# Splitting the first table's conversion into pieces, starting one turn of the second batch tile early, and shortening the last tile's MLP tail across Vector and Scalar engines

A Trainium2 kernel in raw Bass, reviewed for correctness before it was run.

## The reference

~~~python
import numpy as np
import jax
import jax.numpy as jnp
def _softmax(x, axis=-1):
    return jax.nn.softmax(x, axis=axis)
def _gelu(x):
    return jax.nn.gelu(x, approximate=True)
def _silu(x):
    return jax.nn.silu(x)
def _sigmoid(x):
    return jax.nn.sigmoid(x)
def _layernorm(x, axis=-1, eps=1e-05):
    m = jnp.mean(x, axis=axis, keepdims=True)
    v = jnp.var(x, axis=axis, keepdims=True)
    return (x - m) / jnp.sqrt(v + eps)
def _scatter_add(tgt, idx, src, axis=0):
    return tgt.at[idx].add(src)
def _segment_sum(src, seg, n):
    return jax.ops.segment_sum(src, seg, n)
kernel_name = 'mk_dlrm_tower_d1_rec_r8_c4a987'
def setup_inputs(seed: int=0):
    np.random.seed(seed)
    _w = jnp.asarray
    def _rec_inputs():
        import jax
        import jax.numpy as jnp
        _tk = jax.random.key(seed)
        ids = jnp.stack([jax.random.randint(jax.random.fold_in(_tk, 200 + f), (512,), 0, v, jnp.int32) for f, v in enumerate([1000, 1000, 1250, 12500, 1250, 12500, 125000, 1250, 1250, 12500, 1000, 1000, 1250, 12500, 12500, 12500, 12500, 1000, 1000, 12500, 1000, 1000, 1000, 1250, 1000, 1250])], axis=1)
        tbl_0 = 0.05 * jax.random.normal(jax.random.fold_in(_tk, 500 + 0), (1000, 128), jnp.float32)
        tbl_1 = 0.05 * jax.random.normal(jax.random.fold_in(_tk, 500 + 1), (1000, 128), jnp.float32)
        tbl_2 = 0.05 * jax.random.normal(jax.random.fold_in(_tk, 500 + 2), (1250, 128), jnp.float32)
        tbl_3 = 0.05 * jax.random.normal(jax.random.fold_in(_tk, 500 + 3), (12500, 128), jnp.float32)
        tbl_4 = 0.05 * jax.random.normal(jax.random.fold_in(_tk, 500 + 4), (1250, 128), jnp.float32)
        tbl_5 = 0.05 * jax.random.normal(jax.random.fold_in(_tk, 500 + 5), (12500, 128), jnp.float32)
        tbl_6 = 0.05 * jax.random.normal(jax.random.fold_in(_tk, 500 + 6), (125000, 128), jnp.float32)
        tbl_7 = 0.05 * jax.random.normal(jax.random.fold_in(_tk, 500 + 7), (1250, 128), jnp.float32)
        tbl_8 = 0.05 * jax.random.normal(jax.random.fold_in(_tk, 500 + 8), (1250, 128), jnp.float32)
        tbl_9 = 0.05 * jax.random.normal(jax.random.fold_in(_tk, 500 + 9), (12500, 128), jnp.float32)
        tbl_10 = 0.05 * jax.random.normal(jax.random.fold_in(_tk, 500 + 10), (1000, 128), jnp.float32)
        tbl_11 = 0.05 * jax.random.normal(jax.random.fold_in(_tk, 500 + 11), (1000, 128), jnp.float32)
        tbl_12 = 0.05 * jax.random.normal(jax.random.fold_in(_tk, 500 + 12), (1250, 128), jnp.float32)
        tbl_13 = 0.05 * jax.random.normal(jax.random.fold_in(_tk, 500 + 13), (12500, 128), jnp.float32)
        tbl_14 = 0.05 * jax.random.normal(jax.random.fold_in(_tk, 500 + 14), (12500, 128), jnp.float32)
        tbl_15 = 0.05 * jax.random.normal(jax.random.fold_in(_tk, 500 + 15), (12500, 128), jnp.float32)
        tbl_16 = 0.05 * jax.random.normal(jax.random.fold_in(_tk, 500 + 16), (12500, 128), jnp.float32)
        tbl_17 = 0.05 * jax.random.normal(jax.random.fold_in(_tk, 500 + 17), (1000, 128), jnp.float32)
        tbl_18 = 0.05 * jax.random.normal(jax.random.fold_in(_tk, 500 + 18), (1000, 128), jnp.float32)
        tbl_19 = 0.05 * jax.random.normal(jax.random.fold_in(_tk, 500 + 19), (12500, 128), jnp.float32)
        tbl_20 = 0.05 * jax.random.normal(jax.random.fold_in(_tk, 500 + 20), (1000, 128), jnp.float32)
        tbl_21 = 0.05 * jax.random.normal(jax.random.fold_in(_tk, 500 + 21), (1000, 128), jnp.float32)
        tbl_22 = 0.05 * jax.random.normal(jax.random.fold_in(_tk, 500 + 22), (1000, 128), jnp.float32)
        tbl_23 = 0.05 * jax.random.normal(jax.random.fold_in(_tk, 500 + 23), (1250, 128), jnp.float32)
        tbl_24 = 0.05 * jax.random.normal(jax.random.fold_in(_tk, 500 + 24), (1000, 128), jnp.float32)
        tbl_25 = 0.05 * jax.random.normal(jax.random.fold_in(_tk, 500 + 25), (1250, 128), jnp.float32)
        _rk = jax.random.fold_in(_tk, 7)
        r_dense_x = -0.000514642 + 1.00011 * jax.random.normal(jax.random.fold_in(_rk, 101), (512, 128), jnp.float32)
        W_top1 = 0.0456912 * jax.random.normal(jax.random.fold_in(_tk, 801), (479, 512), jnp.float32)
        W_top2 = 0.0441942 * jax.random.normal(jax.random.fold_in(_tk, 802), (512, 256), jnp.float32)
        W_top3 = 0.0625 * jax.random.normal(jax.random.fold_in(_tk, 803), (256, 1), jnp.float32)
        b_top1 = jnp.zeros((512,), jnp.float32)
        b_top2 = jnp.zeros((256,), jnp.float32)
        return (r_dense_x, ids, tbl_0, tbl_1, tbl_2, tbl_3, tbl_4, tbl_5, tbl_6, tbl_7, tbl_8, tbl_9, tbl_10, tbl_11, tbl_12, tbl_13, tbl_14, tbl_15, tbl_16, tbl_17, tbl_18, tbl_19, tbl_20, tbl_21, tbl_22, tbl_23, tbl_24, tbl_25, W_top1, b_top1, W_top2, b_top2, W_top3)
    r_dense_x, ids, tbl_0, tbl_1, tbl_2, tbl_3, tbl_4, tbl_5, tbl_6, tbl_7, tbl_8, tbl_9, tbl_10, tbl_11, tbl_12, tbl_13, tbl_14, tbl_15, tbl_16, tbl_17, tbl_18, tbl_19, tbl_20, tbl_21, tbl_22, tbl_23, tbl_24, tbl_25, W_top1, b_top1, W_top2, b_top2, W_top3 = _rec_inputs()
    def _L0_rec_setup():
        import jax, jax.numpy as jnp
        import numpy as np
        F = 26
        D = 128
        B = 2048
        _TRIU_I, _TRIU_J = np.triu_indices(F + 1, k=1)
        _TRIU_I = jnp.asarray(_TRIU_I)
        _TRIU_J = jnp.asarray(_TRIU_J)
        key = jax.random.key(seed)
        k1, k2 = jax.random.split(key)
        sparse_x = jax.random.normal(k1, (B, F, D), dtype=jnp.float32)
        dense_x = jax.random.normal(k2, (B, D), dtype=jnp.float32)
        return {'sparse_x': sparse_x, 'dense_x': dense_x}
    _L0_rec_all = _L0_rec_setup()
    _L0_rec_in = {k: v for k, v in _L0_rec_all.items() if k in ()}
    del _L0_rec_all
    return {'r_dense_x': r_dense_x, 'ids': ids, 'tbl_0': tbl_0, 'tbl_1': tbl_1, 'tbl_2': tbl_2, 'tbl_3': tbl_3, 'tbl_4': tbl_4, 'tbl_5': tbl_5, 'tbl_6': tbl_6, 'tbl_7': tbl_7, 'tbl_8': tbl_8, 'tbl_9': tbl_9, 'tbl_10': tbl_10, 'tbl_11': tbl_11, 'tbl_12': tbl_12, 'tbl_13': tbl_13, 'tbl_14': tbl_14, 'tbl_15': tbl_15, 'tbl_16': tbl_16, 'tbl_17': tbl_17, 'tbl_18': tbl_18, 'tbl_19': tbl_19, 'tbl_20': tbl_20, 'tbl_21': tbl_21, 'tbl_22': tbl_22, 'tbl_23': tbl_23, 'tbl_24': tbl_24, 'tbl_25': tbl_25, 'W_top1': W_top1, 'b_top1': b_top1, 'W_top2': W_top2, 'b_top2': b_top2, 'W_top3': W_top3}
def reference(r_dense_x, ids, tbl_0, tbl_1, tbl_2, tbl_3, tbl_4, tbl_5, tbl_6, tbl_7, tbl_8, tbl_9, tbl_10, tbl_11, tbl_12, tbl_13, tbl_14, tbl_15, tbl_16, tbl_17, tbl_18, tbl_19, tbl_20, tbl_21, tbl_22, tbl_23, tbl_24, tbl_25, W_top1, b_top1, W_top2, b_top2, W_top3):
    import jax
    import jax.numpy as jnp
    def _L0_rec_ref(sparse_x, dense_x):
        import jax, jax.numpy as jnp
        import numpy as np
        F = 26
        D = 128
        B = 2048
        _TRIU_I, _TRIU_J = np.triu_indices(F + 1, k=1)
        _TRIU_I = jnp.asarray(_TRIU_I)
        _TRIU_J = jnp.asarray(_TRIU_J)
        combined = jnp.concatenate([sparse_x, dense_x[:, None, :]], axis=1)
        interact = jnp.einsum('bfd,bgd->bfg', combined, combined)
        return interact[:, _TRIU_I, _TRIU_J]
    e = jnp.stack([tbl_0[ids[:, 0]], tbl_1[ids[:, 1]], tbl_2[ids[:, 2]], tbl_3[ids[:, 3]], tbl_4[ids[:, 4]], tbl_5[ids[:, 5]], tbl_6[ids[:, 6]], tbl_7[ids[:, 7]], tbl_8[ids[:, 8]], tbl_9[ids[:, 9]], tbl_10[ids[:, 10]], tbl_11[ids[:, 11]], tbl_12[ids[:, 12]], tbl_13[ids[:, 13]], tbl_14[ids[:, 14]], tbl_15[ids[:, 15]], tbl_16[ids[:, 16]], tbl_17[ids[:, 17]], tbl_18[ids[:, 18]], tbl_19[ids[:, 19]], tbl_20[ids[:, 20]], tbl_21[ids[:, 21]], tbl_22[ids[:, 22]], tbl_23[ids[:, 23]], tbl_24[ids[:, 24]], tbl_25[ids[:, 25]]], axis=1)
    z = _L0_rec_ref(e, r_dense_x)
    z = z.reshape(z.shape[0], -1)
    h = jnp.concatenate([z, r_dense_x], axis=1)
    h = jnp.maximum(h @ W_top1 + b_top1, 0.0)
    h = jnp.maximum(h @ W_top2 + b_top2, 0.0)
    y = h @ W_top3
    return y
_drawn_inputs = setup_inputs
def setup_inputs(seed=0):
    import zlib
    import numpy as np
    out = dict(_drawn_inputs(seed))
    spreads = {'b_top1': (0.0, 0.1), 'b_top2': (0.0, 0.1)}
    factors = {}
    for name, (base, spread) in spreads.items():
        noise = np.random.default_rng([zlib.crc32(name.encode()), seed]).standard_normal(out[name].shape)
        drawn = base * np.exp(spread * noise) if base else spread * noise
        out[name] = jnp.asarray(drawn.astype(out[name].dtype))
    for name, factor in factors.items():
        out[name] = (out[name] * factor).astype(out[name].dtype)
    return out
~~~

## The kernel before

This version passed the check below.

~~~python
import concourse.bass as bass
from concourse import mybir
from contextlib import ExitStack
P = 128
LOOKUPS = 7
def dlrm_tower(nc, ids, dense, tables, w1, b1, w2, b2, w3, out):
    fp32 = mybir.dt.float32
    fp32r = mybir.dt.float32r
    fp16 = mybir.dt.float16
    i32 = mybir.dt.int32
    ALU = mybir.AluOpType
    ACT = mybir.ActivationFunctionType
    batch, n_tables = ids.shape
    depth = dense.shape[1]
    assert depth == P
    tiles = batch // P
    feats = n_tables + 1
    hid1, hid2 = w2.shape
    n1, n2 = hid1 // P, hid2 // P
    QUAD = 32
    QUADS = P // QUAD
    cols = feats - 1
    share = [cols // QUADS + (q < cols % QUADS) for q in range(QUADS)]
    first = [sum(share[:q]) for q in range(QUADS)]
    n_z = max(share)
    z_rows = [QUAD * sum(s > c for s in share) for c in range(n_z)]
    def pair(i, g):
        return i * (2 * feats - i - 1) // 2 + g - i - 1
    n_pairs = feats * (feats - 1) // 2
    sizes = [table.shape[0] for table in tables]
    looked = sorted(sorted(range(n_tables), key=lambda f: sizes[f])[:LOOKUPS])
    assert max(sizes[f] for f in looked) <= 2048
    whole = [sizes[f] // P for f in looked]
    rest = [sizes[f] % P for f in looked]
    assert all(rest)
    chunks = [w + 1 for w in whole]
    max_chunks = max(chunks)
    widths = sorted(set(whole))
    RING = 8
    ROWS = 3
    PARTS = 3
    last_chunk = [sum(chunks[:k + 1]) - 1 for k in range(LOOKUPS)]
    gathered = [f for f in range(n_tables) if f not in looked]
    PER = 4
    order = [n_tables] + gathered
    lots = [order[k:k + PER] for k in range(0, len(order), PER)]
    n_lots = len(lots)
    HALF = 16
    HALVES = QUAD // HALF
    assert HALF * cols <= 512
    ctx = ExitStack()
    with ctx:
        def sb(name, shape, dt=fp32):
            return ctx.enter_context(nc.sbuf_tensor(name, shape, dt))
        def pb(name, shape):
            return ctx.enter_context(nc.psum_tensor(name, shape, fp32))
        def sem(name):
            return ctx.enter_context(nc.semaphore(name))
        idx = sb("idx", [P, tiles, n_tables], i32)
        ids16 = sb("ids16", [P, tiles, n_tables], fp16)
        ident16 = sb("ident16", [P, P], fp16)
        table_rows = sb("table_rows", [P, ROWS, max_chunks, depth])
        table_hi = sb("table_hi", [P, PARTS, max_chunks, depth], fp32r)
        table_lo = sb("table_lo", [P, PARTS, max_chunks, depth], fp32r)
        row_of = [sb(f"row_of_{w}", [P, w]) for w in widths]
        minus_row = [sb(f"minus_row_{w}", [P, 1]) for w in widths]
        square = sb("square", [P, batch])
        one = sb("one", [P, 1])
        id_rows = sb("id_rows", [P, 2, batch])
        hot = sb("hot", [P, RING, batch], fp32r)
        rows = sb("rows", [P, tiles, len(order), depth])
        ident = sb("ident", [P, P])
        zero = sb("zero", [P, hid1])
        T = sb("T", [P, batch, feats])
        Z = sb("Z", [P, n_z, batch])
        W1z = sb("W1z", [P, n_z, hid1])
        W1x = sb("W1x", [P, hid1])
        W2 = sb("W2", [P, n1, hid2])
        n_small = n1 + n2 + n2
        small_rows = sb("small_rows", [n_small, P])
        small = sb("small", [P, n_small])
        B1 = small[:, 0:n1]
        B2 = small[:, n1:n1 + n2]
        W3 = small[:, n1 + n2:n_small]
        H1 = sb("H1", [P, n1, P])
        H2 = sb("H2", [P, n2, P])
        y = sb("y", [1, batch])
        pT = [pb(f"pT{i}", [P, PER * P]) for i in range(2)]
        pZ = [pb(f"pZ{i}", [P, HALVES, 512]) for i in range(2)]
        pH1 = pb("pH1", [P, n1 // 2, P])
        pH2 = pb("pH2", [P, n2 + 1, P])
        pY = pH2[0:1, n2, :]
        idx_in = sem("idx_in")
        dense_in = sem("dense_in")
        table_in = [sem(f"table_in_{i}") for i in range(ROWS)]
        ids16_made = sem("ids16_made")
        ids_spread = sem("ids_spread")
        ids_kept = sem("ids_kept")
        hi_made = sem("hi_made")
        lo_made = sem("lo_made")
        hot_made = sem("hot_made")
        squared = sem("squared")
        rest_hot_made = sem("rest_hot_made")
        one_set = sem("one_set")
        hot_used = sem("hot_used")
        looked_kept = sem("looked_kept")
        small_in = sem("small_in")
        small_turned = sem("small_turned")
        small_kept = sem("small_kept")
        w1_in = sem("w1_in")
        w2_in = sem("w2_in")
        rows_in = [[sem(f"rows_in_{t}_{m}") for m in range(n_lots)] for t in range(tiles)]
        ident_set = sem("ident_set")
        ident16_set = sem("ident16_set")
        row_of_set = sem("row_of_set")
        zero_set = sem("zero_set")
        pads_zero = sem("pads_zero")
        w1_zero = sem("w1_zero")
        lot_turned = sem("lot_turned")
        lot_kept_v = sem("lot_kept_v")
        lot_kept_a = sem("lot_kept_a")
        products = sem("products")
        spread_v = sem("spread_v")
        spread_a = sem("spread_a")
        h1_sum = sem("h1_sum")
        h1_kept = sem("h1_kept")
        h2_sum = sem("h2_sum")
        h2_kept = sem("h2_kept")
        y_sum = sem("y_sum")
        y_kept = sem("y_kept")
        y_out = sem("y_out")
        UNITS = [range(0, n1 // 2), range(n1 // 2, n1)]
        def h1_psum(t, n):
            if n in UNITS[0]:
                return pH1[:, n, :]
            k = (n - UNITS[1][0]) * P
            return pZ[(t + 1) % 2][:, HALVES - 1, k:k + P]
        def lot_number(t, m):
            return t * n_lots + m
        def by_act(t, m):
            return t == 0 or m in (0, n_lots - 1)
        def wait_lot_kept(eng, t, m):
            before = [(u, k) for u in range(t + 1) for k in range(n_lots) if (u, k) <= (t, m)]
            count = sum(by_act(u, k) == by_act(t, m) for u, k in before)
            eng.wait_ge(lot_kept_a if by_act(t, m) else lot_kept_v, count)
        def lot_copies(t, m):
            lot = lots[m]
            starts = [s for s, f in enumerate(lot) if s == 0 or f != lot[s - 1] + 1]
            for s0, s1 in zip(starts, starts[1:] + [len(lot)]):
                src = pT[lot_number(t, m) % 2][:, s0 * P:s1 * P].rearrange("d (f b) -> d f b", f=s1 - s0)
                dst = T[:, t * P:(t + 1) * P, lot[s0]:lot[s0] + s1 - s0].rearrange("d b f -> d f b")
                yield dst, src
        def spread_copies(t, h, quads):
            for j in quads:
                b0 = t * P + QUAD * j + HALF * h
                for q in range(QUADS):
                    i0, k = first[q], share[q]
                    src = pZ[t % 2][QUAD * j:QUAD * j + feats, h, 0:HALF * cols]
                    src = src.rearrange("g (s i) -> g s i", i=cols)[:, :, i0:i0 + k]
                    dst = Z[QUAD * q:QUAD * q + feats, 0:k, b0:b0 + HALF]
                    yield dst.rearrange("g i s -> g s i"), src
        LOT_LAG = 2
        LOTS = [range(0, 2), range(2, 3), range(3, n_lots)]
        QUADS_V = range(0, QUADS // 2)
        QUADS_A = range(QUADS // 2, QUADS)
        def load_table(k, queue):
            if k >= ROWS:
                queue.wait_ge(hi_made, k - ROWS + 1)
                queue.wait_ge(lo_made, k - ROWS + 1)
            table, w, n = tables[looked[k]], whole[k], whole[k] * P
            queue.dma_start(table_rows[:, k % ROWS, 0:w, :],
                            table[0:n, :].rearrange("(p c) d -> p c d", c=w)).then_inc(table_in[k % ROWS], 16)
            queue.dma_start(table_rows[0:rest[k], k % ROWS, w, :],
                            table[n:n + rest[k], :]).then_inc(table_in[k % ROWS], 16)
        block = ctx.enter_context(nc.Block())
        @block.sync
        def _(sp):
            sp.dma_start(idx[:, :, :], ids.rearrange("(t p) f -> p t f", p=P)).then_inc(idx_in, 16)
            def load_w1(i):
                q = max(q for q in range(QUADS) if first[q] <= i)
                sp.dma_start(W1z[QUAD * q + i + 1:QUAD * q + feats, i - first[q], :],
                             w1[pair(i, i + 1):pair(i, feats), :]).then_inc(w1_in, 16)
            sp.dma_start(small_rows[0:n1, :], b1.rearrange("(c p) -> c p", p=P)).then_inc(small_in, 16)
            sp.dma_start(small_rows[n1:n1 + n2, :], b2.rearrange("(c p) -> c p", p=P)).then_inc(small_in, 16)
            sp.dma_start(small_rows[n1 + n2:n_small, :],
                          w3.rearrange("(c p) o -> c (p o)", p=P)).then_inc(small_in, 16)
            for k in range(1, ROWS):
                load_table(k, sp)
            sp.dma_start(rows[:, :, 0, :], dense.rearrange("(t p) d -> p t d", p=P)).then_inc(dense_in, 16)
            load_table(ROWS, sp)
            sp.wait_ge(zero_set, 1)
            sp.dma_start(W1z[:, :, :], zero[:, :].unsqueeze(1).broadcast_to((P, n_z, hid1))).then_inc(w1_zero, 16)
            for q in range(QUADS):
                sp.dma_start(Z[QUAD * q + feats:QUAD * (q + 1), :, :],
                             zero[0:QUAD - feats, :].unsqueeze(1).broadcast_to((QUAD - feats, n_z, batch))
                             ).then_inc(pads_zero, 16)
            W1_LOT = 4
            for k in range(ROWS + 1, LOOKUPS):
                load_table(k, sp)
                sp.wait_ge(w1_zero, 16)
                for i in range(W1_LOT * (k - ROWS - 1), W1_LOT * (k - ROWS)):
                    load_w1(i)
            for i in range(W1_LOT * (LOOKUPS - ROWS - 1), cols):
                load_w1(i)
            sp.dma_start(W1x[:, :], w1[n_pairs:n_pairs + depth, :]).then_inc(w2_in, 16)
            sp.dma_start(W2[:, :, :], w2.rearrange("(c p) n -> p c n", p=P)).then_inc(w2_in, 16)
            sp.wait_ge(y_kept, tiles)
            sp.dma_start(out.rearrange("b o -> o b"), y[:, :]).then_inc(y_out, 16)
            sp.wait_ge(y_out, 16)
        @block.gpsimd
        def _(pool):
            nc.gpsimd.memset(ident[:, :], 0.0).then_inc(ident_set, 1)
            pool.wait_ge(ident_set, 1)
            nc.gpsimd.affine_select(out=ident[:, :], in_=ident[:, :], compare_op=ALU.not_equal, fill=1.0,
                                    base=0, pattern=[[-1, P]], channel_multiplier=1).then_inc(ident_set, 1)
            for w, of, minus in zip(widths, row_of, minus_row):
                nc.gpsimd.iota(of[:, :], pattern=[[1, w]], base=0, channel_multiplier=w,
                               allow_small_or_imprecise_dtypes=True).then_inc(row_of_set, 1)
                nc.gpsimd.iota(minus[:, :], pattern=[[1, 1]], base=-w * P, channel_multiplier=-1,
                               allow_small_or_imprecise_dtypes=True).then_inc(row_of_set, 1)
            pool.wait_ge(idx_in, 16)
            for t in range(tiles):
                for m in range(n_lots):
                    for f in lots[m]:
                        if f < n_tables:
                            pool.indirect_dma_start(
                                out=rows[:, t, order.index(f), :], out_offset=None, in_=tables[f],
                                in_offset=bass.IndirectOffsetOnAxis(ap=idx[:, t, f:f + 1], axis=0),
                            ).then_inc(rows_in[t][m], 16)
        @block.vector
        def _(dve):
            nc.vector.memset(zero[:, :], 0.0).then_inc(zero_set, 1)
            nc.vector.memset(one[:, :], 1.0).then_inc(one_set, 1)
            dve.wait_ge(idx_in, 16)
            nc.vector.tensor_copy(ids16[:, :, :], idx[:, :, :]).then_inc(ids16_made, 1)
            dve.wait_ge(ident_set, 2)
            nc.vector.tensor_copy(ident16[:, :], ident[:, :]).then_inc(ident16_set, 1)
            def make_lo(k):
                dve.wait_ge(hi_made, k + 1)
                if k >= PARTS:
                    dve.wait_ge(hot_used, last_chunk[k - PARTS] + 1)
                w, whole_rows, rest_rows = whole[k], table_rows[:, k % ROWS], table_rows[0:rest[k], k % ROWS]
                hi, lo = table_hi[:, k % PARTS], table_lo[:, k % PARTS]
                nc.vector.tensor_tensor(lo[:, 0:w, :], whole_rows[:, 0:w, :], hi[:, 0:w, :], ALU.subtract)
                nc.vector.tensor_tensor(lo[0:rest[k], w, :], rest_rows[:, w, :], hi[0:rest[k], w, :],
                                        ALU.subtract).then_inc(lo_made, 1)
            def make_hot(k, some):
                dve.wait_ge(ids_kept, k + 1)
                if k == 0:
                    dve.wait_ge(row_of_set, 2 * len(widths))
                of = row_of[widths.index(whole[k])]
                for c in some:
                    n = sum(chunks[:k]) + c
                    if n >= RING:
                        dve.wait_ge(hot_used, n - RING + 1)
                    nc.vector.tensor_scalar(hot[:, n % RING, :], id_rows[:, k % 2, :], of[:, c:c + 1], None,
                                            ALU.is_equal).then_inc(hot_made, 1)
            def keep_lot(t, m):
                if not by_act(t, m):
                    dve.wait_ge(lot_turned, lot_number(t, m) + 1)
                    for to, of in lot_copies(t, m):
                        last = nc.vector.tensor_copy(to, of)
                    last.then_inc(lot_kept_v, 1)
            def spread(t, h):
                dve.wait_ge(products, HALVES * t + h + 1)
                for to, of in spread_copies(t, h, QUADS_V):
                    last = nc.vector.tensor_copy(to, of)
                last.then_inc(spread_v, 1)
            def relu2(t):
                dve.wait_ge(h2_sum, t + 1)
                for n in range(n2):
                    last = nc.vector.tensor_scalar(H2[:, n, :], pH2[:, n, :], B2[:, n:n + 1], 0.0,
                                                   ALU.add, ALU.max)
                last.then_inc(h2_kept, 1)
            def keep_y(t):
                dve.wait_ge(y_sum, t + 1)
                nc.vector.tensor_copy(y[:, t * P:(t + 1) * P], pY).then_inc(y_kept, 1)
            for k in range(LOOKUPS):
                early = 2 if k == 0 else 0
                make_hot(k, range(early))
                make_lo(k)
                make_hot(k, range(early, whole[k]))
                if k == 1:
                    dve.wait_ge(small_turned, 1)
                    nc.vector.tensor_copy(small[:, :], pH2[:, 0, 0:n_small]).then_inc(small_kept, 1)
            for t in range(tiles):
                for h in range(HALVES):
                    spread(t, h)
                for part in range(len(LOTS)):
                    if t + 1 < tiles:
                        for m in LOTS[part]:
                            keep_lot(t + 1, m)
                    if part == 0 and t > 0:
                        relu2(t - 1)
                if t > 0:
                    keep_y(t - 1)
            relu2(tiles - 1)
            keep_y(tiles - 1)
        @block.scalar
        def _(act):
            load_table(0, act)
            def keep_ids(k):
                act.wait_ge(ids_spread, k + 1)
                if k >= 2:
                    act.wait_ge(hot_made, sum(whole[:k - 1]))
                nc.scalar.copy(id_rows[:, k % 2, :], pZ[1][:, k % 2, :]).then_inc(ids_kept, 1)
            def make_hi(k):
                act.wait_ge(table_in[k % ROWS], 32 * (k // ROWS + 1))
                if k >= PARTS:
                    act.wait_ge(hot_used, last_chunk[k - PARTS] + 1)
                w = whole[k]
                nc.scalar.copy(table_hi[:, k % PARTS, 0:w, :], table_rows[:, k % ROWS, 0:w, :])
                nc.scalar.copy(table_hi[0:rest[k], k % PARTS, w, :],
                               table_rows[0:rest[k], k % ROWS, w, :]).then_inc(hi_made, 1)
            def make_rest_hot(k):
                if k == 0:
                    act.wait_ge(row_of_set, 2 * len(widths))
                    act.wait_ge(one_set, 1)
                act.wait_ge(ids_kept, k + 1)
                nc.scalar.activation(square[:, :], id_rows[:, k % 2, :], ACT.Square,
                                     bias=minus_row[widths.index(whole[k])][:, :]).then_inc(squared, 1)
                n = last_chunk[k]
                if n >= RING:
                    act.wait_ge(hot_used, n - RING + 1)
                act.wait_ge(squared, k + 1)
                nc.scalar.activation(hot[:, n % RING, :], square[:, :], ACT.Relu,
                                     bias=one[:, :], scale=-2.0).then_inc(rest_hot_made, 1)
            def keep_looked(k):
                act.wait_ge(hot_used, last_chunk[k] + 1)
                nc.scalar.copy(T[:, :, looked[k]], pZ[0][:, k % 2, :]).then_inc(looked_kept, 1)
            def keep_lot(t, m):
                if by_act(t, m):
                    act.wait_ge(lot_turned, lot_number(t, m) + 1)
                    for to, of in lot_copies(t, m):
                        last = nc.scalar.copy(to, of)
                    last.then_inc(lot_kept_a, 1)
            def spread(t, h):
                act.wait_ge(products, HALVES * t + h + 1)
                for to, of in spread_copies(t, h, QUADS_A):
                    last = nc.scalar.copy(to, of)
                last.then_inc(spread_a, 1)
            def relu1(t, part):
                act.wait_ge(h1_sum, 2 * t + part + 1)
                if t == 0 and part == 0:
                    act.wait_ge(small_kept, 1)
                for n in UNITS[part]:
                    last = nc.scalar.activation(H1[:, n, :], h1_psum(t, n), ACT.Relu, bias=B1[:, n:n + 1])
                last.then_inc(h1_kept, 1)
            keep_ids(0)
            make_hi(0)
            make_rest_hot(0)
            keep_ids(1)
            make_hi(1)
            for k in range(LOOKUPS):
                if k + 2 < LOOKUPS:
                    make_hi(k + 2)
                keep_looked(k)
                if k + 1 < LOOKUPS:
                    make_rest_hot(k + 1)
                if k + 2 < LOOKUPS:
                    keep_ids(k + 2)
                if 0 <= k - LOT_LAG < n_lots:
                    keep_lot(0, k - LOT_LAG)
            for m in range(LOOKUPS - LOT_LAG, n_lots):
                keep_lot(0, m)
            for t in range(tiles):
                for h in range(HALVES):
                    spread(t, h)
                for part in range(len(LOTS)):
                    if t + 1 < tiles:
                        for m in LOTS[part]:
                            keep_lot(t + 1, m)
                    if part == 0:
                        relu1(t, 0)
                relu1(t, 1)
        @block.tensor
        def _(pe):
            def turn_small():
                pe.wait_ge(ident_set, 2)
                pe.wait_ge(small_in, 48)
                nc.tensor.transpose(pH2[:, 0, 0:n_small], small_rows[:, :],
                                    ident[0:n_small, 0:n_small]).then_inc(small_turned, 1)
            def spread_ids(k):
                if k == 0:
                    pe.wait_ge(ids16_made, 1)
                    pe.wait_ge(ident16_set, 1)
                if k >= 2:
                    pe.wait_ge(ids_kept, k - 1)
                f = looked[k]
                for t in range(tiles):
                    last = nc.tensor.matmul(pZ[1][:, k % 2, t * P:(t + 1) * P],
                                            ids16[:, t, f:f + 1].broadcast_to((P, P)), ident16[:, :],
                                            start=True, stop=True)
                last.then_inc(ids_spread, 1)
            def look_up(k):
                if k >= 2:
                    pe.wait_ge(looked_kept, k - 1)
                pe.wait_ge(lo_made, k + 1)
                for c in range(chunks[k]):
                    n = sum(chunks[:k]) + c
                    r = P if c < whole[k] else rest[k]
                    if c < whole[k]:
                        pe.wait_ge(hot_made, sum(whole[:k]) + c + 1)
                    else:
                        pe.wait_ge(rest_hot_made, k + 1)
                    nc.tensor.matmul(pZ[0][:, k % 2, :], table_hi[0:r, k % PARTS, c, :], hot[0:r, n % RING, :],
                                     start=c == 0, stop=False)
                    nc.tensor.matmul(pZ[0][:, k % 2, :], table_lo[0:r, k % PARTS, c, :], hot[0:r, n % RING, :],
                                     start=False, stop=c == whole[k]).then_inc(hot_used, 1)
            def turn_lot(t, m):
                n = lot_number(t, m)
                if n >= 2:
                    wait_lot_kept(pe, (n - 2) // n_lots, (n - 2) % n_lots)
                if n_tables in lots[m] and t == 0:
                    pe.wait_ge(ident_set, 2)
                    pe.wait_ge(dense_in, 16)
                pe.wait_ge(rows_in[t][m], 16 * sum(f < n_tables for f in lots[m]))
                for s, f in enumerate(lots[m]):
                    last = nc.tensor.transpose(pT[n % 2][:, s * P:(s + 1) * P],
                                               rows[:, t, order.index(f), :], ident[:, :])
                last.then_inc(lot_turned, 1)
            def interact(t):
                if t == 0:
                    pe.wait_ge(looked_kept, LOOKUPS)
                if t >= 2:
                    pe.wait_ge(spread_v, HALVES * (t - 1))
                    pe.wait_ge(spread_a, HALVES * (t - 1))
                wait_lot_kept(pe, t, n_lots - 2)
                wait_lot_kept(pe, t, n_lots - 1)
                for s in range(QUAD):
                    if s == HALF and t > 0:
                        pe.wait_ge(h1_kept, 2 * t)
                    for j in range(QUADS):
                        b = t * P + QUAD * j + s
                        c0 = (s % HALF) * cols
                        last = nc.tensor.matmul(
                            pZ[t % 2][QUAD * j:QUAD * j + feats, s // HALF, c0:c0 + cols],
                            T[:, b, :], T[:, b, 0:cols], start=True, stop=True)
                    if s % HALF == HALF - 1:
                        last.then_inc(products, 1)
            def layer1(t, n):
                if n == 0:
                    if t == 0:
                        pe.wait_ge(w1_in, 16 * cols)
                        pe.wait_ge(w2_in, 32)
                        pe.wait_ge(pads_zero, 16 * QUADS)
                    else:
                        pe.wait_ge(h1_kept, 2 * t)
                    pe.wait_ge(spread_v, HALVES * (t + 1))
                    pe.wait_ge(spread_a, HALVES * (t + 1))
                bs, ns = slice(t * P, (t + 1) * P), slice(n * P, (n + 1) * P)
                nc.tensor.matmul(h1_psum(t, n), W1x[:, ns], T[:, bs, feats - 1], start=True, stop=False)
                for c in range(n_z):
                    k = z_rows[c]
                    last = nc.tensor.matmul(h1_psum(t, n), W1z[0:k, c, ns], Z[0:k, c, bs],
                                            start=False, stop=c == n_z - 1)
                if n in (UNITS[0][-1], UNITS[1][-1]):
                    last.then_inc(h1_sum, 1)
            def layer2(t):
                if t == 0:
                    pe.wait_ge(small_kept, 1)
                else:
                    pe.wait_ge(y_kept, t)
                for n in range(n2):
                    for c in range(n1):
                        if n == 0 and c in (UNITS[0][0], UNITS[1][0]):
                            pe.wait_ge(h1_kept, 2 * t + 1 + (c in UNITS[1]))
                        last = nc.tensor.matmul(pH2[:, n, :], W2[:, c, n * P:(n + 1) * P], H1[:, c, :],
                                                start=c == 0, stop=c == n1 - 1)
                last.then_inc(h2_sum, 1)
            def layer3(t):
                pe.wait_ge(h2_kept, t + 1)
                for c in range(n2):
                    last = nc.tensor.matmul(pY, W3[:, c:c + 1], H2[:, c, :], start=c == 0, stop=c == n2 - 1)
                last.then_inc(y_sum, 1)
            spread_ids(0)
            turn_small()
            for k in range(LOOKUPS):
                if k + 1 < LOOKUPS:
                    spread_ids(k + 1)
                look_up(k)
                if 0 <= k - LOT_LAG < n_lots:
                    turn_lot(0, k - LOT_LAG)
            for m in range(LOOKUPS - LOT_LAG, n_lots):
                turn_lot(0, m)
            interact(0)
            def turn_lots(t, part):
                if t < tiles:
                    for m in LOTS[part]:
                        turn_lot(t, m)
            for t in range(tiles):
                turn_lots(t + 1, 0)
                if t > 0:
                    layer2(t - 1)
                for n in range(n1):
                    layer1(t, n)
                    if n in (1, 2):
                        turn_lots(t + 1, n)
                if t > 0:
                    layer3(t - 1)
                if t + 1 < tiles:
                    interact(t + 1)
            layer2(tiles - 1)
            layer3(tiles - 1)
def kernel(**inputs):
    import numpy as np
    import concourse.bacc as bacc
    from concourse import mybir as mb
    from concourse.bass_utils import run_bass_kernel_spmd
    nc = bacc.Bacc("TRN2", target_bir_lowering=False, num_devices=1)
    arrays, aps = {}, {}
    for name, value in inputs.items():
        a = np.ascontiguousarray(value)
        arrays[f"in_{name}"] = a
        aps[name] = nc.dram_tensor(f"in_{name}", a.shape, mb.dt.from_np(a.dtype), kind="ExternalInput").ap()
    batch, n_tables = inputs["ids"].shape
    out = nc.dram_tensor("out", (batch, 1), mb.dt.float32, kind="ExternalOutput").ap()
    dlrm_tower(nc, aps["ids"], aps["r_dense_x"], [aps[f"tbl_{f}"] for f in range(n_tables)],
               aps["W_top1"], aps["b_top1"], aps["W_top2"], aps["b_top2"], aps["W_top3"], out)
    result = run_bass_kernel_spmd(nc, [arrays], core_ids=[0])
    return result.results[0]["out"]
~~~

## The change

The change trims idle time at both ends of the kernel. At the start, table 0 is converted to its high and low parts in two pieces, so that the one-hot matmuls can begin after three chunks, and the first lot of tile 1 is turned before `interact(0)`. At the end, layer 2 of the last tile runs in step with the remaining layer 1 blocks, using separate PSUM banks. Its second half is rectified on the Scalar engine while the Vector engine takes the first half, and layer 3 takes each half as it becomes ready.

~~~diff
--- before.py
+++ after.py
@@ -38,8 +38,11 @@
     widths = sorted(set(whole))
     RING = 8
     ROWS = 3
     PARTS = 3
+    pieces = [[(0, w // 2), (w // 2, w)] if k == 0 else [(0, w)] for k, w in enumerate(whole)]
+    def pieces_made(k):
+        return sum(len(p) for p in pieces[:k + 1])
     last_chunk = [sum(chunks[:k + 1]) - 1 for k in range(LOOKUPS)]
     gathered = [f for f in range(n_tables) if f not in looked]
     PER = 4
     order = [n_tables] + gathered
@@ -130,12 +133,20 @@
         y_kept = sem("y_kept")
         y_out = sem("y_out")
         UNITS = [range(0, n1 // 2), range(n1 // 2, n1)]
         def h1_psum(t, n):
+            if t + 1 == tiles and n == n1 - 1:
+                return pZ[(t + 1) % 2][:, 0, 0:P]
             if n in UNITS[0]:
                 return pH1[:, n, :]
             k = (n - UNITS[1][0]) * P
             return pZ[(t + 1) % 2][:, HALVES - 1, k:k + P]
+        def relu1_parts(t):
+            return UNITS if t + 1 < tiles else [UNITS[0]] + [range(n, n + 1) for n in UNITS[1]]
+        def h2_psum(t, n):
+            return pH1[:, n - 1, :] if t + 1 == tiles and n > 0 else pH2[:, n, :]
+        def y_psum(t):
+            return pT[0][0:1, 0:P] if t + 1 == tiles else pY
         def lot_number(t, m):
             return t * n_lots + m
         def by_act(t, m):
             return t == 0 or m in (0, n_lots - 1)
@@ -160,14 +171,15 @@
                     dst = Z[QUAD * q:QUAD * q + feats, 0:k, b0:b0 + HALF]
                     yield dst.rearrange("g i s -> g s i"), src
         LOT_LAG = 2
         LOTS = [range(0, 2), range(2, 3), range(3, n_lots)]
+        AHEAD = 1
         QUADS_V = range(0, QUADS // 2)
         QUADS_A = range(QUADS // 2, QUADS)
         def load_table(k, queue):
             if k >= ROWS:
-                queue.wait_ge(hi_made, k - ROWS + 1)
-                queue.wait_ge(lo_made, k - ROWS + 1)
+                queue.wait_ge(hi_made, pieces_made(k - ROWS))
+                queue.wait_ge(lo_made, pieces_made(k - ROWS))
             table, w, n = tables[looked[k]], whole[k], whole[k] * P
             queue.dma_start(table_rows[:, k % ROWS, 0:w, :],
                             table[0:n, :].rearrange("(p c) d -> p c d", c=w)).then_inc(table_in[k % ROWS], 16)
             queue.dma_start(table_rows[0:rest[k], k % ROWS, w, :],
@@ -230,21 +242,25 @@
         @block.vector
         def _(dve):
             nc.vector.memset(zero[:, :], 0.0).then_inc(zero_set, 1)
             nc.vector.memset(one[:, :], 1.0).then_inc(one_set, 1)
+            dve.wait_ge(ident_set, 2)
+            nc.vector.tensor_copy(ident16[:, :], ident[:, :]).then_inc(ident16_set, 1)
             dve.wait_ge(idx_in, 16)
             nc.vector.tensor_copy(ids16[:, :, :], idx[:, :, :]).then_inc(ids16_made, 1)
-            dve.wait_ge(ident_set, 2)
-            nc.vector.tensor_copy(ident16[:, :], ident[:, :]).then_inc(ident16_set, 1)
-            def make_lo(k):
-                dve.wait_ge(hi_made, k + 1)
+            def make_lo(k, piece):
+                dve.wait_ge(hi_made, pieces_made(k - 1) + piece + 1)
                 if k >= PARTS:
                     dve.wait_ge(hot_used, last_chunk[k - PARTS] + 1)
-                w, whole_rows, rest_rows = whole[k], table_rows[:, k % ROWS], table_rows[0:rest[k], k % ROWS]
+                c0, c1 = pieces[k][piece]
                 hi, lo = table_hi[:, k % PARTS], table_lo[:, k % PARTS]
-                nc.vector.tensor_tensor(lo[:, 0:w, :], whole_rows[:, 0:w, :], hi[:, 0:w, :], ALU.subtract)
-                nc.vector.tensor_tensor(lo[0:rest[k], w, :], rest_rows[:, w, :], hi[0:rest[k], w, :],
-                                        ALU.subtract).then_inc(lo_made, 1)
+                done = nc.vector.tensor_tensor(lo[:, c0:c1, :], table_rows[:, k % ROWS, c0:c1, :],
+                                               hi[:, c0:c1, :], ALU.subtract)
+                if c1 == whole[k]:
+                    r = rest[k]
+                    done = nc.vector.tensor_tensor(lo[0:r, c1, :], table_rows[0:r, k % ROWS, c1, :],
+                                                   hi[0:r, c1, :], ALU.subtract)
+                done.then_inc(lo_made, 1)
             def make_hot(k, some):
                 dve.wait_ge(ids_kept, k + 1)
                 if k == 0:
                     dve.wait_ge(row_of_set, 2 * len(widths))
@@ -267,34 +283,42 @@
                     last = nc.vector.tensor_copy(to, of)
                 last.then_inc(spread_v, 1)
             def relu2(t):
                 dve.wait_ge(h2_sum, t + 1)
-                for n in range(n2):
-                    last = nc.vector.tensor_scalar(H2[:, n, :], pH2[:, n, :], B2[:, n:n + 1], 0.0,
+                for n in range(n2 if t + 1 < tiles else 1):
+                    last = nc.vector.tensor_scalar(H2[:, n, :], h2_psum(t, n), B2[:, n:n + 1], 0.0,
                                                    ALU.add, ALU.max)
                 last.then_inc(h2_kept, 1)
             def keep_y(t):
                 dve.wait_ge(y_sum, t + 1)
-                nc.vector.tensor_copy(y[:, t * P:(t + 1) * P], pY).then_inc(y_kept, 1)
+                nc.vector.tensor_copy(y[:, t * P:(t + 1) * P], y_psum(t)).then_inc(y_kept, 1)
             for k in range(LOOKUPS):
-                early = 2 if k == 0 else 0
-                make_hot(k, range(early))
-                make_lo(k)
-                make_hot(k, range(early, whole[k]))
+                if k == 0:
+                    make_hot(k, range(0, 2))
+                    make_lo(k, 0)
+                    make_hot(k, range(2, 3))
+                    make_lo(k, 1)
+                    make_hot(k, range(3, whole[k]))
+                else:
+                    make_lo(k, 0)
+                    make_hot(k, range(whole[k]))
                 if k == 1:
                     dve.wait_ge(small_turned, 1)
                     nc.vector.tensor_copy(small[:, :], pH2[:, 0, 0:n_small]).then_inc(small_kept, 1)
+            for m in range(AHEAD):
+                keep_lot(1, m)
             for t in range(tiles):
                 for h in range(HALVES):
                     spread(t, h)
                 for part in range(len(LOTS)):
                     if t + 1 < tiles:
                         for m in LOTS[part]:
-                            keep_lot(t + 1, m)
+                            if t > 0 or m >= AHEAD:
+                                keep_lot(t + 1, m)
                     if part == 0 and t > 0:
                         relu2(t - 1)
-                if t > 0:
-                    keep_y(t - 1)
+                    if part == 1 and t > 0:
+                        keep_y(t - 1)
             relu2(tiles - 1)
             keep_y(tiles - 1)
         @block.scalar
         def _(act):
@@ -307,12 +331,14 @@
             def make_hi(k):
                 act.wait_ge(table_in[k % ROWS], 32 * (k // ROWS + 1))
                 if k >= PARTS:
                     act.wait_ge(hot_used, last_chunk[k - PARTS] + 1)
-                w = whole[k]
-                nc.scalar.copy(table_hi[:, k % PARTS, 0:w, :], table_rows[:, k % ROWS, 0:w, :])
-                nc.scalar.copy(table_hi[0:rest[k], k % PARTS, w, :],
-                               table_rows[0:rest[k], k % ROWS, w, :]).then_inc(hi_made, 1)
+                for c0, c1 in pieces[k]:
+                    done = nc.scalar.copy(table_hi[:, k % PARTS, c0:c1, :], table_rows[:, k % ROWS, c0:c1, :])
+                    if c1 == whole[k]:
+                        done = nc.scalar.copy(table_hi[0:rest[k], k % PARTS, c1, :],
+                                              table_rows[0:rest[k], k % ROWS, c1, :])
+                    done.then_inc(hi_made, 1)
             def make_rest_hot(k):
                 if k == 0:
                     act.wait_ge(row_of_set, 2 * len(widths))
                     act.wait_ge(one_set, 1)
@@ -339,12 +365,12 @@
                 for to, of in spread_copies(t, h, QUADS_A):
                     last = nc.scalar.copy(to, of)
                 last.then_inc(spread_a, 1)
             def relu1(t, part):
-                act.wait_ge(h1_sum, 2 * t + part + 1)
+                act.wait_ge(h1_sum, len(UNITS) * t + part + 1)
                 if t == 0 and part == 0:
                     act.wait_ge(small_kept, 1)
-                for n in UNITS[part]:
+                for n in relu1_parts(t)[part]:
                     last = nc.scalar.activation(H1[:, n, :], h1_psum(t, n), ACT.Relu, bias=B1[:, n:n + 1])
                 last.then_inc(h1_kept, 1)
             keep_ids(0)
             make_hi(0)
@@ -362,18 +388,26 @@
                 if 0 <= k - LOT_LAG < n_lots:
                     keep_lot(0, k - LOT_LAG)
             for m in range(LOOKUPS - LOT_LAG, n_lots):
                 keep_lot(0, m)
+            for m in range(AHEAD):
+                keep_lot(1, m)
             for t in range(tiles):
                 for h in range(HALVES):
                     spread(t, h)
                 for part in range(len(LOTS)):
                     if t + 1 < tiles:
                         for m in LOTS[part]:
-                            keep_lot(t + 1, m)
+                            if t > 0 or m >= AHEAD:
+                                keep_lot(t + 1, m)
                     if part == 0:
                         relu1(t, 0)
-                relu1(t, 1)
+                for part in range(1, len(relu1_parts(t))):
+                    relu1(t, part)
+            act.wait_ge(h2_sum, tiles + n2 - 1)
+            for n in range(1, n2):
+                last = nc.scalar.activation(H2[:, n, :], h2_psum(tiles - 1, n), ACT.Relu, bias=B2[:, n:n + 1])
+            last.then_inc(h2_kept, 1)
         @block.tensor
         def _(pe):
             def turn_small():
                 pe.wait_ge(ident_set, 2)
@@ -394,10 +428,12 @@
                 last.then_inc(ids_spread, 1)
             def look_up(k):
                 if k >= 2:
                     pe.wait_ge(looked_kept, k - 1)
-                pe.wait_ge(lo_made, k + 1)
                 for c in range(chunks[k]):
+                    for piece, (c0, c1) in enumerate(pieces[k]):
+                        if c == c0:
+                            pe.wait_ge(lo_made, pieces_made(k - 1) + piece + 1)
                     n = sum(chunks[:k]) + c
                     r = P if c < whole[k] else rest[k]
                     if c < whole[k]:
                         pe.wait_ge(hot_made, sum(whole[:k]) + c + 1)
@@ -453,26 +489,32 @@
                 for c in range(n_z):
                     k = z_rows[c]
                     last = nc.tensor.matmul(h1_psum(t, n), W1z[0:k, c, ns], Z[0:k, c, bs],
                                             start=False, stop=c == n_z - 1)
-                if n in (UNITS[0][-1], UNITS[1][-1]):
+                if n in [part[-1] for part in relu1_parts(t)]:
                     last.then_inc(h1_sum, 1)
-            def layer2(t):
-                if t == 0:
-                    pe.wait_ge(small_kept, 1)
-                else:
-                    pe.wait_ge(y_kept, t)
-                for n in range(n2):
-                    for c in range(n1):
-                        if n == 0 and c in (UNITS[0][0], UNITS[1][0]):
-                            pe.wait_ge(h1_kept, 2 * t + 1 + (c in UNITS[1]))
-                        last = nc.tensor.matmul(pH2[:, n, :], W2[:, c, n * P:(n + 1) * P], H1[:, c, :],
-                                                start=c == 0, stop=c == n1 - 1)
-                last.then_inc(h2_sum, 1)
+            def layer2(t, some):
+                if 0 in some:
+                    if t == 0:
+                        pe.wait_ge(small_kept, 1)
+                    else:
+                        pe.wait_ge(y_kept, t)
+                steps = [(n, c) for n in range(n2) for c in some]
+                if t + 1 == tiles:
+                    steps = [(n, c) for c in some for n in range(n2)]
+                for n, c in steps:
+                    for part, units in enumerate(relu1_parts(t)):
+                        if n == 0 and c == units[0]:
+                            pe.wait_ge(h1_kept, len(UNITS) * t + part + 1)
+                    last = nc.tensor.matmul(h2_psum(t, n), W2[:, c, n * P:(n + 1) * P], H1[:, c, :],
+                                            start=c == 0, stop=c == n1 - 1)
+                    if c == n1 - 1 and (n == n2 - 1 or t + 1 == tiles):
+                        last.then_inc(h2_sum, 1)
             def layer3(t):
-                pe.wait_ge(h2_kept, t + 1)
                 for c in range(n2):
-                    last = nc.tensor.matmul(pY, W3[:, c:c + 1], H2[:, c, :], start=c == 0, stop=c == n2 - 1)
+                    if c == 0 or t + 1 == tiles:
+                        pe.wait_ge(h2_kept, t + 1 + c)
+                    last = nc.tensor.matmul(y_psum(t), W3[:, c:c + 1], H2[:, c, :], start=c == 0, stop=c == n2 - 1)
                 last.then_inc(y_sum, 1)
             spread_ids(0)
             turn_small()
             for k in range(LOOKUPS):
@@ -482,26 +524,31 @@
                 if 0 <= k - LOT_LAG < n_lots:
                     turn_lot(0, k - LOT_LAG)
             for m in range(LOOKUPS - LOT_LAG, n_lots):
                 turn_lot(0, m)
+            for m in range(AHEAD):
+                turn_lot(1, m)
             interact(0)
             def turn_lots(t, part):
                 if t < tiles:
                     for m in LOTS[part]:
-                        turn_lot(t, m)
+                        if t > 1 or m >= AHEAD:
+                            turn_lot(t, m)
             for t in range(tiles):
                 turn_lots(t + 1, 0)
                 if t > 0:
-                    layer2(t - 1)
+                    layer2(t - 1, range(n1))
                 for n in range(n1):
+                    if t + 1 == tiles and n == n1 - 1:
+                        layer2(t, UNITS[0])
                     layer1(t, n)
                     if n in (1, 2):
                         turn_lots(t + 1, n)
-                if t > 0:
-                    layer3(t - 1)
+                    if n == 1 and t > 0:
+                        layer3(t - 1)
                 if t + 1 < tiles:
                     interact(t + 1)
-            layer2(tiles - 1)
+            layer2(tiles - 1, UNITS[1])
             layer3(tiles - 1)
 def kernel(**inputs):
     import numpy as np
     import concourse.bacc as bacc
~~~

## The check

The check is the build for the chip, then a run in the instruction-level simulator with its race detector on. The run must end, and the outputs must be finite and agree with the reference within bounds. The ways it can end:

A. it passes
B. a data race: two accesses to the same memory (SBUF, PSUM or DRAM) that nothing orders, a PSUM bank conflict among them
C. a semaphore race: a wait that different increments can meet, or an increment or clear that is not ordered with a wait and can change what the wait sees
D. deadlock or hang: instructions wait on each other for ever, whether the build finds the cycle, the simulator stops, or the run times out
E. NaN or inf turns up in an output or on the way
F. wrong values: finite, but they differ from the reference by more than the check allows
G. a read of memory that was never written or still holds another tile's data, or an access out of bounds
H. the build refuses the kernel: no space, an operand or instruction that the hardware rules do not allow, or a check of the builder such as low-precision accumulation
I. the chip stops the program with an error

## The review, before the run

Real numbers: `tiles` = 4, `n1` = 4, `n2` = 2, `n_lots` = 5. All seven looked-up tables have 1000 rows, so `whole` = 7, `rest` = 104 and `chunks` = 8.

**Pieces.** `pieces[0]` is (0,3),(3,7) and every other table has (0,7). `pieces_made(-1)` is 0 and `pieces_made(k)` is k+2. Scalar increments `hi_made` once per piece, and `make_lo(0,0)` and `make_lo(0,1)` wait for 1 and 2. PE waits for `lo_made` 1 at c=0 and 2 at c=3. The remainder chunk c=7 is covered because the second piece increments after the remainder subtract. `load_table(3)` waits for 2 on both semaphores, so no staging row is overwritten early. Safe.

**Start order.** On Vector, `make_hot(0)` needs `row_of_set` 2, which GpSimd gives after its iotas, and `ids_kept` 1, which Scalar gives before `make_hi(0)`. For k≥1, `make_lo` now precedes the `ids_kept` wait, and nothing it touches depends on that wait. No cycle found.

**AHEAD.** `turn_lot(1,0)` is lot 5 in `pT[1]` and waits for lot 3, kept by Scalar. `by_act(1,0)` is true, so Scalar keeps it after (0,4), and the order of `lot_kept_a` counts is unchanged. The later loops skip exactly that lot. The writes to T for tile 1 are disjoint from `interact(0)`'s reads.

**Moved layer 3.** `layer3(t-1)` at n==1 needs `relu2(t-1)`, which Vector does in part 0. `keep_y(t-1)` follows in part 1, after `keep_lot(t+1,2)`, whose turn PE issues before `layer3`. No cycle.

**Last tile's PSUM.**
- `h1_psum(3,3)` is `pZ[0]` half 0, free since `spread(2)`, and in a different bank from block 2 in half 1.
- Layer 2 n=1 opens its group in `pH1` only after `h1_kept` 7, when `relu1(3,0)` has read both blocks.
- Layer 2 n=0 sits in `pH2`, guarded by `y_kept` 3. The two interleaved groups are in different banks, so neither `start` clears the other's written-bits, which the Trainium skill's PSUM page places per bank and quadrant.
- `y_psum(3)` is `pT[0]`, last used by lot 18 and released by `interact(3)`'s `wait_lot_kept(pe, t, n_lots - 2)`.

**h1 counts.** Tiles 0–2 give 6. The last tile gives 7, 8, 9, and the waits in `relu1` and `layer2` use the same numbers. `h2_sum` reaches 4 at (n=0, c=3) and 5 at (n=1, c=3).

**h2_kept, the place to trust least.** Before the change only Vector incremented it. Now Vector's `relu2(3)` increments it after writing `H2[:, 0, :]`, and Scalar's closing `last.then_inc(h2_kept, 1)` increments the same semaphore after writing `H2[:, 1, :]`. The value beforehand is 3.

PE runs `pe.wait_ge(h2_kept, t + 1 + c)`: 4 before reading `H2[:, 0, :]`, then 5 before reading `H2[:, 1, :]`. Vector starts at `h2_sum` 4 and Scalar at 5, but nothing makes Scalar's increment follow Vector's, nor follow PE's wait for 4. If Scalar finishes first, the wait for 4 passes and PE reads `H2[:, 0, :]` before Vector has written it.

Only the wait for 5 is unambiguous. In simulated time Vector probably finishes first, since it starts one matmul earlier, so the numbers would come out right. A detector that asks which increments could satisfy a wait should still object. Elsewhere in the kernel each semaphore has one incrementing engine or is awaited only at its full total; `spread_v`/`spread_a` and `lot_kept_v`/`lot_kept_a` are split by engine. The passing version therefore gives no evidence that a mixed count is tolerated.

**Other H2 hazards.** Scalar's overwrite of `H2[:, 1, :]` follows `layer3(2)` through `h2_sum`. Scalar has already waited for `small_kept`, so `B2` is valid.

**Numerics and shapes.** The same adds and ReLUs are done, with the same accumulation order per output. No uninitialised read was found.

Chances: A 0.17, B 0.06, C 0.70, D 0.02, E 0.01, F 0.01, G 0.01, H 0.01, I 0.01.

Forecast: C.

## The result

The version failed with a semaphore race.

~~~text
SemaphoreRace: PE (I-1907) waits for semaphore $156 h2_kept >= 4, which can be met by DVE (I-610) (incremented it to 4) and also by Activation (I-840) (incremented it to 5): on hardware the wait may pass after either.
~~~

## The repair

A later version passed the same check. Against the failing version:

~~~diff
--- before.py
+++ after.py
@@ -129,6 +129,7 @@
         h1_kept = sem("h1_kept")
         h2_sum = sem("h2_sum")
         h2_kept = sem("h2_kept")
+        h2_kept_a = sem("h2_kept_a")
         y_sum = sem("y_sum")
         y_kept = sem("y_kept")
         y_out = sem("y_out")
@@ -406,7 +407,7 @@
             act.wait_ge(h2_sum, tiles + n2 - 1)
             for n in range(1, n2):
                 last = nc.scalar.activation(H2[:, n, :], h2_psum(tiles - 1, n), ACT.Relu, bias=B2[:, n:n + 1])
-            last.then_inc(h2_kept, 1)
+            last.then_inc(h2_kept_a, 1)
         @block.tensor
         def _(pe):
             def turn_small():
@@ -510,9 +511,10 @@
                     if c == n1 - 1 and (n == n2 - 1 or t + 1 == tiles):
                         last.then_inc(h2_sum, 1)
             def layer3(t):
+                pe.wait_ge(h2_kept, t + 1)
                 for c in range(n2):
-                    if c == 0 or t + 1 == tiles:
-                        pe.wait_ge(h2_kept, t + 1 + c)
+                    if c == 1 and t + 1 == tiles:
+                        pe.wait_ge(h2_kept_a, 1)
                     last = nc.tensor.matmul(y_psum(t), W3[:, c:c + 1], H2[:, c, :], start=c == 0, stop=c == n2 - 1)
                 last.then_inc(y_sum, 1)
             spread_ids(0)
~~~

## Which parts matter

Each of these was run through the same check:

- only the part of the repair at lines 132 to 132 (from `y_sum = sem("y_sum")`) of the failing version: failed with a semaphore race, as before
- the repair without its part at lines 409 to 409 (from `last.then_inc(h2_kept, 1)`) of the failing version: failed with a semaphore race, as before
- the repair without its part at lines 513 to 515 (from `for c in range(n2):`) of the failing version: deadlocked ("DeadlockException: Deadlock detected! / simulate(): machine quiescent with 10 timeline(s) still parked — deadlock: /   core 0 I-115: parked on SemWait { wait: SyncWait { sync_type: semaphore, id: 159, ant_name: Some("y_kept"), wait_mode: sem_ge_imm, wait_value: Some(4), wait_reg: None }, receive_overhead_ns: 0 }")

## Why

**The fault.** In the failing version two engines increment one semaphore, and a wait takes a value between their increments. Vector ends `relu2(t)` with `last.then_inc(h2_kept, 1)`, once per tile. With `tiles` = 4, tiles 0 to 2 bring `h2_kept` to 3. For the last tile the work is split. `relu2(3)` covers only n=0, because of `range(n2 if t + 1 < tiles else 1)`. Scalar's closing loop covers n=1 and ends with its own `last.then_inc(h2_kept, 1)`.

PE runs `pe.wait_ge(h2_kept, t + 1 + c)` in `layer3(3)`: 4 before reading `H2[:, 0, :]`, then 5 before reading `H2[:, 1, :]`. The wait for 4 is meant for Vector's increment. From 3, however, either engine's increment makes 4.

Nothing orders the two. Vector starts at `h2_sum` 4, signalled by the (n=0, c=3) matmul. Scalar starts at `h2_sum` 5, signalled by the (n=1, c=3) matmul that follows it. From there to their increments neither Vector nor Scalar waits for the other, and Scalar does not wait for PE to pass its wait for 4.

In this run Vector incremented first, as "incremented it to 4" and "incremented it to 5" show. The detector objects because the other order is equally allowed.

Earlier waits are not exposed. Scalar's increment needs `h2_sum` 5, which PE signals only after `layer3(2)` has passed its wait for 3.

**The repair.** Three pieces act together.

- `h2_kept_a = sem("h2_kept_a")` only creates the name. Run alone, it failed as before.
- `last.then_inc(h2_kept_a, 1)` moves Scalar's increment away, so `h2_kept` has Vector as its only incrementer and 4 means Vector's fourth `relu2`. Without this piece the semaphore race remained.
- The change in `layer3` asks for Scalar's half with `pe.wait_ge(h2_kept_a, 1)` at c=1 of the last tile. With the old `layer3` kept, the run deadlocked.

That deadlock follows from the counts. PE waits for `h2_kept` 5 at c=1 of `layer3(3)`, while Vector makes only four increments. The `y_sum` increment comes later in `layer3`, so it is never reached. Vector stays at `keep_y(3)`, and the Sync engine stays at `sp.wait_ge(y_kept, tiles)`. The printed timeline is that last one: `y_kept` is awaited at 4 nowhere else.

Moving `pe.wait_ge(h2_kept, t + 1)` out of the loop is the old c=0 wait in another place, with the same value for every tile. It does not itself remove the race.

This is a cure. Each half of `H2` for the last tile is now guarded by a semaphore that only its writer increments, so the order holds whichever engine finishes first. For earlier tiles Vector writes both halves before its single increment, so one wait suffices.

**Not settled.** The run without Scalar's piece also contains a wait on `h2_kept_a` that nothing increments. It reported the race, and whether it would have hung afterwards is not shown. No run shows the failing version's output values. Keeping one semaphore and waiting for 5 before both reads should also remove the ambiguity, at the cost of the overlap; not run.

## On a chip

Yes, it could do harm. The Trainium skill's "Trainium Architecture — The Big Picture" says that engines run in parallel and synchronize only through semaphores, so if Scalar finished first, PE could pass the wait for 4 and read `H2[:, 0, :]` before Vector had replaced tile 2's values, giving finite but wrong outputs for the last 128 rows. The code shows that this order is allowed; how often it would occur is not shown, and Vector's signal comes one matmul earlier.

## The review in hindsight

The review was right in both letter and place. The deciding step was to list every increment of `h2_kept` after the split, set the starting value at 3, and ask who could make it 4: "nothing makes Scalar's increment follow Vector's, nor follow PE's wait for 4". Its guess that Vector would finish first in simulated time matches the tool's counts.

One supporting sentence is inaccurate. It says that elsewhere each semaphore "has one incrementing engine or is awaited only at its full total". `table_in[0]` is a counterexample: `load_table(0, act)` issues table 0 from Scalar's queue, Sync issues tables 3 and 6, and `make_hi` waits for 32, 64 and 96.

The earlier version passed with that arrangement. There each later load waits for the `hi_made` count of the table it replaces, which Scalar reaches only after its wait for that table (32, then 64) has passed. So the passing version did hold evidence: a mixed count with an intermediate wait was accepted there, where the later increments are ordered after that wait. This sharpens the argument, since `h2_kept` lacks exactly such an order, and it leaves the verdict unchanged.

## What to carry to other kernels

When work that one engine did is split between two engines, list every increment of its completion semaphore again, and for each wait ask which increments could supply the last count. Where every increment adds the same amount, as here, a wait for an intermediate value is sound only if the increments not meant for it are ordered after the increments that are, or after the wait itself; otherwise give each engine its own semaphore, or wait for the full total. Move the increment and the wait together: here, moving only the increment deadlocked, and moving only the wait left the race.
